# A change to a kernel

A Trainium2 kernel in Tile. Each change is traced through the code before it is run; then its result is given, and at the end why.

## The inputs

From the reference program:

~~~python
kernel_name = 'mk_cond_resid_d4_seqx_r4_77dd00'
~~~

The reference program's inputs, by name, type and shape:

~~~text
x: float32 [8, 256, 1024]
itok_B_0_7: int32 [8]
condB_coeff: float32 [8]
itok_B_3_7: int32 [8]
mask_Bx4096x4096_ik1: int32 [8, 1024, 1024]
L0_cond_W: float32 [1024, 1024]
L0_cond_Wr: float32 [8, 1024]
L0_cond_A: float32 [8, 16, 1024]
L0_cond_B: float32 [8, 1024, 16]
L1_cond_W: float32 [1024, 1024]
L1_cond_b: float32 [1024]
L2_cond_weight: float32 [8, 1024, 1024]
L3_cond_A: float32 [8, 1024, 16]
L3_cond_B: float32 [8, 16, 1024]
~~~

## The kernel

This version passes the check below.

~~~python
from contextlib import ExitStack
import concourse.bass as bass
import concourse.tile as tile
from concourse import mybir
from concourse.masks import make_identity
from concourse._compat import with_exitstack
F32 = mybir.dt.float32
FR = mybir.dt.float32r
I32 = mybir.dt.int32
AF = mybir.ActivationFunctionType
ALU = mybir.AluOpType
AX = mybir.AxisListType
P = 128
NB = 8
T = 256
N = 2 * T
K = 8
E = 8
R = 16
HI_AHEAD = 4
LO_AHEAD = 3
LOAD_AHEAD = 9
MERGE_AHEAD = 7
ADDED = 4
RAW_BUFS = 9
WARM = 10
LAGS = {("L1", 6, 1): 2, ("L1", 7, 0): 2, ("L1", 7, 1): 3, ("L2", 0, 0): 3, ("L2", 0, 1): 2}
@with_exitstack
def kernel_body(ctx: ExitStack, tc: tile.TileContext, x, lang, coeff, ids,
                           mask, w0, wr, la, lb, w1, b1, w2, a3, b3, out):
    nc = tc.nc
    PS = bass.MemoryType.PSUM
    ctx.enter_context(tc.manual_schedule())
    cst = ctx.enter_context(tc.tile_pool(name="cst", bufs=1))
    reg = ctx.enter_context(tc.tile_pool(name="reg", bufs=1))
    rawp = ctx.enter_context(tc.tile_pool(name="raw", bufs=RAW_BUFS))
    wp = ctx.enter_context(tc.tile_pool(name="w", bufs=4))
    l3p = ctx.enter_context(tc.tile_pool(name="l3", bufs=2))
    gp = ctx.enter_context(tc.tile_pool(name="g", bufs=1))
    ps = ctx.enter_context(tc.tile_pool(name="ps", bufs=2, space=PS))
    aux = ctx.enter_context(tc.tile_pool(name="aux", bufs=1, space=PS))
    dram = ctx.enter_context(tc.tile_pool(name="dram", bufs=1, space=bass.MemoryType.DRAM))
    f32 = lambda ap: ap.bitcast(F32)
    mm = nc.tensor.matmul
    copy = nc.scalar.copy
    def tt(o, a, b, op):
        nc.vector.tensor_tensor(o, a, b, op)
    def bank(n, name):
        return aux.tile([P, N], F32, tag=f"ax{n}", name=name)
    def region(n, name, shape, dtype):
        return reg.tile(shape, dtype, tag=f"r{n}", name=name)
    hl_tile = lambda n, name: region(n, name, [P, K, 2, 2, T], FR)
    wrs = cst.tile([P, K, 32], F32, name="wrs")
    zeros = gp.tile([P, N], F32, tag="lg", name="zeros", bufs=3)[:, :P]
    nc.vector.memset(zeros, 0.0)
    ident = cst.tile([P, P], F32, name="ident")
    make_identity(nc, ident)
    rev = cst.tile([P, 1, E], F32, name="rev")
    for e in range(E):
        nc.gpsimd.memset(rev[:, :, e:e + 1], float(E - e))
    sel = cst.tile([P, R], F32, name="sel")
    nc.vector.tensor_copy(sel, ident[:, :R])
    for g in range(1, 4):
        tt(sel, sel, ident[:, 32 * g:32 * g + R], ALU.add)
    sel4 = cst.tile([P, 192], FR, name="sel4")
    nc.vector.memset(f32(sel4), 0.0)
    nc.vector.tensor_copy(sel4[:, 64:128].rearrange("p (c r) -> p c r", r=R),
                          sel.rearrange("p (o r) -> p o r", o=1).to_broadcast([P, 4, R]))
    sel_of = [sel4[:, 64:192], sel4[:, 0:128]]
    low_a = cst.tile([P, 1], F32, name="low_a")
    low_r = cst.tile([P, 1], F32, name="low_r")
    for t, w in ((low_a, R), (low_r, 2 * R)):
        nc.vector.tensor_reduce(
            t, ident.rearrange("p (a b c) -> p a b c", b=2, c=w)[:, :, 1, :], AX.XY, ALU.add)
        nc.vector.tensor_scalar(t, t, -1.0, None, ALU.mult)
    lang_i = cst.tile([P, NB], I32, name="lang_i")
    c_sb = cst.tile([P, NB], F32, name="c_sb")
    ids_raw = cst.tile([1, NB], I32, name="ids_raw")
    b1_sb = cst.tile([P, K], F32, name="b1_sb")
    bias = cst.tile([P, NB // 2, E], F32, name="bias")
    c2 = cst.tile([P, NB], F32, name="c2")
    negc = cst.tile([P, NB], F32, name="negc")
    ids_sb = cst.tile([1, NB], I32, name="ids_sb")
    lang_f = cst.tile([P, NB], F32, name="lang_f")
    neg = cst.tile([1, NB], F32, name="neg")
    idf = cst.tile([1, NB], F32, name="idf")
    cst.tile([P, 8], F32, name="fill")
    lbs = [cst.tile([P, K * P], FR, name=f"lb{n}") for n in range(2)]
    def load_constants():
        nc.sync.dma_start(lang_i, lang.rearrange("(a b) -> a b", a=1).to_broadcast([P, NB]))
        nc.sync.dma_start(c_sb, coeff.rearrange("(a b) -> a b", a=1).to_broadcast([P, NB]))
        nc.sync.dma_start(ids_raw, ids.rearrange("(a b) -> a b", a=1))
        nc.sync.dma_start(b1_sb, b1)
    def constants():
        nc.vector.tensor_scalar(lang_f, lang_i, -1.0, float(E), ALU.mult, ALU.add)
        for b in range(2):
            r = slice(64 * b, 64 * b + 64)
            tt(bias[r], rev[r].to_broadcast([64, NB // 2, E]),
               lang_f[r].rearrange("p (q b o) -> p b q o", b=2, o=1)[:, b]
               .to_broadcast([64, NB // 2, E]), ALU.is_equal)
        nc.vector.tensor_scalar(bias, bias, 5.0, None, ALU.mult)
        nc.vector.tensor_scalar(c2, c_sb, 2.0, None, ALU.mult)
        nc.vector.tensor_scalar(negc, c_sb, -1.0, None, ALU.mult)
        nc.vector.tensor_scalar(neg, ids_raw, 0.0, float(E), ALU.is_lt, ALU.mult)
        tt(idf, ids_raw, neg, ALU.add)
        nc.vector.tensor_scalar(ids_sb, idf, 0.0, float(E - 1), ALU.max, ALU.min)
    adapters = {}
    def adapter(b):
        if b not in adapters:
            adapters[b] = nc.sync.value_load(ids_sb[0:1, b:b + 1], min_val=0, max_val=E - 1)
        return adapters[b]
    GA, GX, GC, GH = (None, None), (1, 2), (3, 1), (2, 3)
    slots = []
    items = []
    first = []
    def add_slot(slot, blocks):
        slots.append(slot)
        first.append(len(items))
        items.extend(blocks)
    L0_PRODUCTS = [("A11", "B11"), ("A12", "B21"), None, ("S1", "T1"), ("S4", "B22"),
                   ("S2", "T2"), ("S3", "T3"), ("A22", "T4")]
    for g in range(2):
        s = 0
        for pr in L0_PRODUCTS:
            for h in range(2):
                if pr is None:
                    quad = ("B12", "B22")[h]
                    add_slot(("L0", g, s, None), [("L0", g, quad, 0), ("L0", g, quad, 1)])
                else:
                    add_slot(("L0", g, s, None), [("L0", g, pr[1], h), ("L0", g, pr[0], h)])
                s += 1
        for q in (2 * g, 2 * g + 1):
            for m in range(K):
                for j in range(2):
                    add_slot(("L1", q, m, j), [("L1", q, m, j)])
            order = [(m, j) for m in range(K) for j in range(2)]
            if q == NB // 2 - 1:
                order[-6:] = [(m, j) for j in range(2) for m in range(K - 3, K)]
            for m, j in order:
                add_slot(("L2", q, m, j), [("L2", q, m, j)])
    units = [n for n, s in enumerate(slots) if s[0] != "L0"]
    pos = {slots[n]: i for i, n in enumerate(units)}
    def pair_of(g, j):
        return 2 * g + 1 - j
    X, G, W0, LA = {}, {}, {}, {}
    def quad(g, name):
        where = {"S1": "A21", "S2": "A11", "S3": "A21", "S4": "A12",
                 "T1": "B11", "T2": "B21", "T3": "B12", "T4": "B21"}.get(name, name)
        if where[0] == "A":
            return [W0[g, where, h] for h in range(2)]
        i, j = int(where[1]) - 1, int(where[2]) - 1
        return [X[g][:, j, 4 * i + 2 * h:4 * i + 2 * h + 2, :] for h in range(2)]
    raws, w1raw = {}, {}
    his, los = {}, {}
    def source(n):
        kind, q, m, j = items[n]
        if kind == "L0":
            return quad(q, m)[j]
        r = raws[n]
        return (f32(r) if kind == "L1" else r)
    def load_w0(g, name, h):
        i, j = int(name[1]) - 1, int(name[2]) - 1
        nc.sync.dma_start(W0[g, name, h], w0[i, 2 * j + h])
    def alloc_w0(g, name, h):
        W0[g, name, h] = rawp.tile([P, 2, 4 * P], F32, tag="raw", name=f"{name}{h}_{g}")
    def load_x(g, j, k0, k1):
        nc.sync.dma_start(X[g][:, j, k0:k1], x[pair_of(g, j)][:, k0:k1])
    def by_dma(q, m):
        return q % 2 == 0 and 2 * m < ADDED
    def load_unit(i):
        kind, q, m, j = slots[units[i]]
        n = first[units[i]]
        b = 2 * q + j
        if kind == "L1":
            if j == 0 and not by_dma(q, m):
                w = rawp.tile([P, K, P], F32, tag="w1", name=f"w1_{q}_{m}", bufs=2)
                nc.sync.dma_start(w, w1[m])
                w1raw[q, m] = w
            t = rawp.tile([P, K, P], I32, tag="raw", name=f"raw{n}")
            nc.sync.dma_start(t, mask[b, m])
        else:
            t = rawp.tile([P, K, P], F32, tag="raw", name=f"raw{n}")
            src = w2[bass.ds(adapter(b), 1), m]
            nc.sync.dma_start(t, src.rearrange("a p k c -> (a p) k c"))
        raws[n] = t
    def fold_block(t, eng=None):
        (eng or nc.gpsimd).tensor_tensor(t, t, ident, ALU.add)
    def fold_quad(t, h, eng=None):
        for k in range(2):
            c = (2 * h + k) * P
            fold_block(t[:, k, c:c + P], eng)
    folded = set()
    def fold(n):
        if n >= len(items) or n in folded:
            return
        folded.add(n)
        kind, q, m, j = items[n]
        if kind == "L2":
            fold_block(raws[n][:, m, :])
        elif kind == "L0" and m in ("A11", "A22"):
            fold_quad(W0[q, m, j], j)
    def merge_scale(n):
        _, q, m, j = items[n]
        b = 2 * q + j
        nc.scalar.activation(f32(raws[n]), raws[n], AF.Identity, bias=negc[:, b:b + 1],
                             scale=c2[:, b:b + 1])
    def merge_add(n):
        _, q, m, j = items[n]
        s = f32(raws[n])
        if by_dma(q, m):
            fold_block(s[:, m, :])
            nc.gpsimd.dma_start(s, w1[m], accum_op=ALU.add)
            return
        if j == 0:
            fold_block(w1raw[q, m][:, m, :])
        tt(s, s, w1raw[q, m], ALU.add)
    flat = lambda ap: ap.rearrange("p a b -> p (a b)")
    def prep_hi(n):
        if n not in his:
            his[n] = wp.tile([P, 1024], FR, tag="whi", name=f"whi{n}", bufs=HI_AHEAD + 1)
        return his[n]
    def prep_lo(n):
        if n not in los:
            los[n] = wp.tile([P, 1024], FR, tag="wlo", name=f"wlo{n}", bufs=LO_AHEAD + 1)
        return los[n]
    ready = dict(hi=4, lo=4)
    def highs(n):
        for i in range(ready["hi"], min(n + 1, len(items))):
            fold(i)
            copy(prep_hi(i), flat(source(i)))
        ready["hi"] = max(ready["hi"], n + 1)
    def lows(n):
        for i in range(ready["lo"], min(n + 1, len(items))):
            tt(prep_lo(i), flat(source(i)), f32(his[i]), ALU.subtract)
            if items[i][0] != "L0":
                raws.pop(i)
        ready["lo"] = max(ready["lo"], n + 1)
    pls = {}
    def logits(p):
        a, j = p // 2, 1 - p % 2
        if p == pair_of(1, 0):
            pls[p] = pls[p - 1][:, P:2 * P]
        else:
            pls[p] = bank(j, f"pl{p}")
        for k in range(K):
            for g in range(4):
                mm(pls[p][32 * g:32 * g + 32, :P], wrs[:, k, :],
                   X[a][:, j, k, g * P:(g + 1) * P], start=(k == 0), stop=(k == K - 1))
    gxs, routed = {}, {}
    def router(pairs):
        n4 = 4 * len(pairs)
        t = lambda nm, w: gp.tile([P, n4, w], F32, tag=nm, name=nm)
        lt = t("lt", 32)
        for i, p in enumerate(pairs):
            nc.vector.transpose(flat(lt[:, 4 * i:4 * i + 4]), pls.pop(p)[:, :P])
        lv = t("lv", E)
        np = len(pairs)
        tt(lv.rearrange("p (q n) e -> p q n e", q=np),
           lt.rearrange("p (q n) e -> p q n e", q=np)[:, :, :, :E],
           bias[:, pairs[0]:pairs[0] + np].rearrange("p q (o e) -> p q o e", o=1)
           .to_broadcast([P, np, 4, E]), ALU.add)
        revb = rev.to_broadcast([P, n4, E])
        def top(v, nm):
            mx = t(f"mx{nm}", 1)
            nc.vector.tensor_reduce(mx, v, AX.X, ALU.max)
            eq = t(f"eq{nm}", E)
            tt(eq, v, mx.to_broadcast([P, n4, E]), ALU.is_equal)
            tt(eq, eq, revb, ALU.mult)
            fi = t(f"fi{nm}", 1)
            nc.vector.tensor_reduce(fi, eq, AX.X, ALU.max)
            oh = t(f"oh{nm}", E)
            tt(oh, revb, fi.to_broadcast([P, n4, E]), ALU.is_equal)
            return mx, oh
        m1, oh1 = top(lv, "1")
        rest = t("rest", E)
        nc.vector.scalar_tensor_tensor(rest, oh1, -3.0e38, lv, ALU.mult, ALU.add)
        m2, oh2 = top(rest, "2")
        d = t("d", 1)
        tt(d, m2, m1, ALU.subtract)
        routed[tuple(pairs)] = lt, d, oh1, oh2
    def weigh(pairs):
        n4 = 4 * len(pairs)
        t = lambda nm, w: gp.tile([P, n4, w], F32, tag=nm, name=nm)
        lt, d, oh1, oh2 = routed.pop(tuple(pairs))
        ex = t("ex", 1)
        nc.scalar.activation(ex, d, AF.Exp)
        den = t("den", 1)
        nc.vector.tensor_scalar(den, ex, 1.0, 0.5, ALU.add, ALU.mult)
        wt1 = t("wt1", 1)
        nc.vector.reciprocal(wt1, den)
        wt2 = t("wt2", 1)
        tt(wt2, wt1, ex, ALU.mult)
        tt(oh1, oh1, wt1.to_broadcast([P, n4, E]), ALU.mult)
        tt(oh2, oh2, wt2.to_broadcast([P, n4, E]), ALU.mult)
        tt(lt[:, :, :E], oh1, oh2, ALU.add)
        for i, p in enumerate(pairs):
            gate4 = lt[:, 4 * i:4 * i + 4]
            if p == pair_of(0, 0):
                gxs[p] = gp.tile([P, 4 * E, R], F32, tag="lg", name=f"gx{p}", bufs=3)
                nc.vector.tensor_copy(gxs[p].rearrange("p (n e) r -> p n e r", n=4),
                                      gate4[:, :, :E].rearrange("p n (e o) -> p n e o", o=1)
                                      .to_broadcast([P, 4, E, R]))
                continue
            gxs[p] = gp.tile([P, P], F32, tag=f"gx{i}", name=f"gx{p}")
            nc.vector.transpose(gxs[p], flat(gate4))
    gts, gates, phs, by_expert = {}, {}, {}, {}
    def expand(p):
        by_expert[p] = dram.tile([E, N], F32, tag=f"gates{p}", name=f"gates{p}")
        gx = gxs.pop(p)
        for g in range(4):
            nc.sync.dma_start(by_expert[p][:, g * P:(g + 1) * P], gx[32 * g:32 * g + E])
    def gates_by_transpose(p):
        pg = bank(1 - p % 2, f"pg{p}")
        gx = gxs.pop(p)
        for n in range(4):
            nc.tensor.transpose(pg[:, n * P:(n + 1) * P],
                                gx[:, n * E:(n + 1) * E, :].rearrange("p e r -> p (e r)"),
                                ident)
        gts[p] = gp.tile([P, N], F32, tag="lg", name=f"gt{p}", bufs=3)
        copy(gts[p].rearrange("p (g n i) -> p n g i", g=4, n=4),
             pg.rearrange("p (n g i) -> p n g i", g=4, n=4))
    def gates_by_rank(p):
        gts[p] = gp.tile([P, N], F32, tag="lg", name=f"gt{p}", bufs=3)
        src = by_expert.pop(p).rearrange("e (o t) -> e o t", o=1).to_broadcast([E, R, N])
        nc.sync.dma_start(gts[p], src)
    def split_gates(key, gt):
        hi = gp.tile([P, N], FR, tag="ghi", name="ghi", bufs=2)
        lo = gp.tile([P, N], FR, tag="glo", name="glo", bufs=2)
        copy(hi, gt)
        tt(lo, gt, f32(hi), ALU.subtract)
        gates[key] = hi, lo
    def gate(p):
        tt(gts[p], phs.pop(p), gts[p], ALU.mult)
    def gate_difference(g):
        a, b = (gts.pop(pair_of(g, j)) for j in range(2))
        tt(a, a, b, ALU.subtract)
        split_gates(("diff", g), a)
    l3, l3b, l3raw, xts = {}, {}, {}, {}
    def load_l3(b):
        if b % 2 == 0:
            l3raw[b // 2] = rawp.tile([P, K * P], F32, tag="w1", name=f"a3raw{b}", bufs=2)
        half = slice(64 * (b % 2), 64 * (b % 2) + 64)
        nc.sync.dma_start(l3raw[b // 2][half],
                          a3[bass.ds(adapter(b), 1)].rearrange("a r o -> (a r) o"))
        bt = l3p.tile([P, K, 32], F32, tag="b3", name=f"b3_{b}")
        nc.sync.dma_start(bt, b3[bass.ds(adapter(b), 1)].rearrange("a p k r -> (a p) k r"))
        l3b[b] = bt
    def low_rows(t, low, whole):
        nc.vector.scalar_tensor_tensor(t, f32(t), low, whole, ALU.mult, ALU.add)
    def prep_l3(q):
        raw = l3raw.pop(q)
        at = l3p.tile([P, K * P], FR, tag="a3", name=f"a3_{q}", bufs=1)
        copy(at, raw)
        low_rows(at, low_a, raw)
        l3[q] = at
    pbs, prs, sums = {}, {}, {}
    fillers = []
    def proj_pair(q, n):
        pb = bank(n, f"pb{q}")
        for j in range(2):
            b = 2 * q + j
            for k in range(K):
                c = 32 * (k % 4)
                mm(pb[c:c + 32, j * T:(j + 1) * T], l3b[b][:, k, :], xts[b][:, k, :],
                   start=(k < 4), stop=(k >= 4))
        hi = gp.tile([P, N], FR, tag="lg", name=f"pbhi{q}", bufs=3)
        lo = gp.tile([P, N], FR, tag="lg", name=f"pblo{q}", bufs=3)
        copy(hi, pb)
        tt(lo, pb, f32(hi), ALU.subtract)
        prs[q] = hi, lo
    def rank_pair(q, n, banks):
        hi, lo = prs.pop(q)
        pr = bank(n, f"pr{q}")
        for j in range(2):
            ts = slice(j * T, (j + 1) * T)
            mm(pr[:, ts], sel_of[j], hi[:, ts], start=True, stop=False)
            mm(pr[:, ts], sel_of[j], lo[:, ts], start=False, stop=True)
        rt = l3p.tile([P, N], FR, tag="rt", name=f"rt{q}", bufs=1)
        copy(rt, pr)
        low_rows(rt, low_r, pr)
        for m in range(0, K, 2):
            n2 = [banks[(m + i) % len(banks)] for i in range(2)]
            fillers.append(lambda m=m, n2=n2: finish_pair(q, m, rt, n2))
    stores = []
    def finish_pair(q, m, rt, n):
        xt2 = xts[q, 2]
        for i in range(2):
            po = bank(n[i], f"pf{q}_{m + i}")
            mm(po, l3[q][:, (m + i) * P:(m + i + 1) * P], rt, start=True, stop=True)
            xs = xt2[:, :, m + i, :]
            tt(xs, po.rearrange("p (b t) -> p b t", b=2), xs, ALU.add)
        for j in range(2):
            stores.append(lambda b=2 * q + j, xt=xt2[:, j]: nc.sync.dma_start(
                out[b, :, m:m + 2, :], xt[:, m:m + 2, :]))
    def leave(b, m, po):
        xt = xts[b]
        xs = xt[:, m:m + 2, :].rearrange("p m t -> p (m t)")
        tt(xs, po, xs, ALU.add)
        stores.append(lambda: nc.sync.dma_start(out[b, :, m:m + 2, :], xt[:, m:m + 2, :]))
    def finish(b, m, rt, n):
        at = l3[b // 2]
        po = bank(n, f"pf{b}_{m}")
        for i in range(2):
            mm(po[:, i * T:(i + 1) * T], at[:, (m + i) * P:(m + i + 1) * P], rt, start=True,
               stop=True)
        leave(b, m, po)
    def fill(n=1):
        for _ in range(min(n, len(fillers))):
            fillers.pop(0)()
    def store():
        while stores:
            stores.pop(0)()
    def proj(b, h, n):
        if h == 0:
            pbs[b] = bank(n, f"pb{b}")
        last = b == NB - 1
        for k in range(4 * h, 4 * h + 4):
            if last and k == K - 1:
                continue
            g = k % 4
            mm(pbs[b][32 * g:32 * g + 32, :T], l3b[b][:, k, :], xts[b][:, k, :],
               start=(h == 0), stop=(h == 1 or last and k == 3))
        if h == 1:
            pb = pbs.pop(b)
            pr = bank(n + 2, f"pr{b}")
            prs[b] = pr
            if last:
                raw = gp.tile([P, T], F32, tag="lg", name="pbraw", bufs=3)
                copy(raw, pb[:, :T])
                sums[b] = lambda: mm(pr[:, :T], f32(sel_of[1]), raw, start=True, stop=False)
                return
            hi = gp.tile([P, T], FR, tag="lg", name=f"pbhi{b}", bufs=3)
            lo = gp.tile([P, T], FR, tag="lg", name=f"pblo{b}", bufs=3)
            copy(hi, pb[:, :T])
            tt(lo, pb[:, :T], f32(hi), ALU.subtract)
            def both():
                mm(pr[:, :T], sel_of[0], hi, start=True, stop=False)
                mm(pr[:, :T], sel_of[0], lo, start=False, stop=True)
            sums[b] = both
    def parts_of_rank(b):
        pr = prs.pop(b)[:, :T]
        rt = l3p.tile([P, T], FR, tag="rt1", name=f"rt{b}", bufs=2)
        copy(rt, pr)
        low_rows(rt, low_r, pr)
        return rt
    b3_last = wrs[:, :4, :].rearrange("p a b -> p (a b)")
    def last_block():
        nc.vector.memset(b3_last[:, :64], 0.0)
        nc.vector.tensor_copy(b3_last[:, 64:].rearrange("p (c r) -> p c r", r=R),
                              l3b[NB - 1][:, K - 1:, :R].to_broadcast([P, 4, R]))
    def rank(b):
        sums.pop(b)()
        rt = parts_of_rank(b)
        for m in range(0, K, 2):
            fillers.append(lambda m=m: finish(b, m, rt, (0, 2)[m // 2 % 2]))
    def high_run(po, hi, xhl, j, early=(), mid=()):
        for k in range(K):
            c = slice(k * P, (k + 1) * P)
            link(po, hi[:, c], xhl[:, k, j].rearrange("p h t -> p (h t)"), start=(k == 0),
                 stop=False)
            if k == 1:
                for f in early:
                    f()
        for f in mid:
            f()
    def low_run(po, lo, xhl, j, late=()):
        for k in range(K):
            c = slice(k * P, (k + 1) * P)
            link(po[:, :T], lo[:, c], xhl[:, k, j, 0, :], start=False, stop=(k == K - 1))
        for f in late:
            f()
    def three(po, hi, lo, xhl, j, mid):
        for k in range(K):
            c = slice(k * P, (k + 1) * P)
            for h in range(2):
                mm(po, hi[:, c], xhl[:, k, j, h, :], start=(k + h == 0), stop=False)
        for f in mid:
            f()
        for k in range(K):
            c = slice(k * P, (k + 1) * P)
            mm(po, lo[:, c], xhl[:, k, j, 0, :], start=False, stop=(k == K - 1))
    hls = {}
    summed = []
    done = []
    def evacuate(between=None):
        ready_now = summed[:]
        pairs = done[:]
        summed.clear()
        done.clear()
        for xs, hi, lo in ready_now:
            copy(hi, xs)
        out_of = []
        for po, b1c, xs, hi, lo in pairs:
            if po.shape[-1] == T:
                copy(xs, po)
                continue
            if b1c is None:
                copy(xs, po[:, :, T:])
            else:
                xs = gp.tile([P, 2, T], F32, tag="sum", name="sum", bufs=2)[:, :po.shape[1]]
                nc.scalar.activation(xs, po[:, :, T:], AF.Identity, bias=b1c)
                summed.append((xs, hi, lo))
            out_of.append((po, xs))
        for xs, hi, lo in ready_now:
            tt(lo, xs, f32(hi), ALU.subtract)
        for po, xs in out_of:
            tt(xs, po[:, :, :T], xs, ALU.add)
        if between:
            between()
    mms = {}
    la_w = {}
    def c_block(g, name, t):
        i = {"C11": 0, "U1": 1, "C21": 1, "W": 2, "C12": 2, "V": 3, "C22": 3}[name]
        return G[g][:, i, 2 * t:2 * t + 2, :]
    def chain(g, n):
        mms[g] = [ps.tile([P, 2, N], F32, tag="mm", name=f"mm{g}_{n}_{t}") for t in range(2)]
    def link(*args, **kw):
        mm(*args, skip_group_check=True, **kw)
    def product(s, g, kks, start=False, lora=None, mid=(), order=range(4)):
        n = first[slot_of[g, s]]
        w = [t.rearrange("p (k c) -> p k c", k=2) for t in (his[n + 1], los[n + 1])]
        v = [t.rearrange("p (k c) -> p k c", k=2) for t in (his[n], los[n])]
        out_of = lambda m: mms[g][m // 2][:, m % 2, :]
        if lora:
            for hi in (True, False):
                for m in range(4):
                    lora(m, out_of(m), hi)
        for i, m in enumerate(order):
            o = out_of(m)
            c = slice(m * P, (m + 1) * P)
            if i == 2:
                for f in mid:
                    f()
            for k in kks:
                link(o, w[0][:, k, c], v[0][:, k], start=(start and k == 0), stop=False)
                link(o, w[0][:, k, c], v[1][:, k], start=False, stop=False)
            for k in kks:
                link(o, w[1][:, k, c], v[0][:, k], start=False, stop=(k == 1))
    def experts(g, p, n, k, kk):
        if k == 0:
            phs[p] = bank(3 - p % 2, f"ph{p}")
        v = [t.rearrange("p (k c) -> p k c", k=2) for t in (his[n], los[n])]
        hi, lo = (t[:, k % 4, :] for t in la_w[g, k // 4])
        mm(phs[p], hi, v[0][:, kk], start=(k == 0), stop=False)
        mm(phs[p], hi, v[1][:, kk], start=False, stop=False)
        mm(phs[p], lo, v[0][:, kk], start=False, stop=(k == K - 1))
    def lora(p, w):
        def part(m, o, high=None, stop=False):
            hi, lo = gates[p]
            if high is not False:
                link(o, w[0](m), hi, start=False, stop=False)
                link(o, w[1](m), hi, start=False, stop=False)
            if not high:
                link(o, w[0](m), lo, start=False, stop=stop)
        return part
    def lb_half(i):
        return [lambda m, t=t: t[:, (4 * i + m) * P:(4 * i + m + 1) * P] for t in lbs]
    slot_of = {(s[1], s[2]): n for n, s in enumerate(slots) if s[0] == "L0"}
    def la_parts(g, k0, k1):
        h = k0 // 4
        if (g, h) not in la_w:
            la_w[g, h] = [gp.tile([P, 4, P], FR, tag=tag, name=f"la{tag}", bufs=2)
                          for tag in ("ghi", "glo")]
        k = slice(k0 - 4 * h, k1 - 4 * h)
        raw = LA[g][:, k0:k1]
        hi, lo = la_w[g, h]
        copy(hi[:, k], raw)
        tt(lo[:, k], raw, f32(hi[:, k]), ALU.subtract)
    def sub(g, o, a, b, h):
        q = [flat(quad(g, n)[h]) for n in (o, a, b)]
        tt(q[0], q[1], q[2], ALU.subtract)
    def split_c(p, i):
        g = p // 2
        q, t = divmod(i, 2)
        src = c_block(g, f"C{q + 1}{2 - p % 2}", t).rearrange("p k (j t) -> p k j t", j=2)
        if i == 0:
            hls["L1", p] = hl_tile(GH[g], f"hl1_{p}")
        hl = hls["L1", p][:, 2 * i:2 * i + 2]
        copy(hl[:, :, :, 0, :], src)
        tt(hl[:, :, :, 1, :], src, f32(hl[:, :, :, 0, :]), ALU.subtract)
    def l0_works(g):
        p0, p1 = pair_of(g, 0), pair_of(g, 1)
        w = {}
        def at(s, *fs):
            w.setdefault(s, []).extend(fs)
        def add(name, h, src):
            nc.gpsimd.dma_start(quad(g, name)[h], src, accum_op=ALU.add)
        def s1_add(h):
            fold_quad(quad(g, "S1")[h], h)
            add("S1", h, w0[1, 2 + h])
        def s3_add(h):
            t = quad(g, "S3")[h]
            copy(flat(t), flat(quad(g, "S2")[h]))
            fold_quad(t, h)
            add("S3", h, w0[1, 2 + h])
        def s4_add(h):
            copy(flat(quad(g, "S4")[h]), flat(quad(g, "S2")[h]))
            add("S4", h, w0[0, 2 + h])
        def less(h, name, j, i):
            t = flat(quad(g, name)[h])
            nc.scalar.mul(t, t, -1.0)
            add(name, h, x[pair_of(g, j)][:, 4 * i + 2 * h:4 * i + 2 * h + 2])
        def both(f, *args):
            return [lambda h=h: f(h, *args) for h in range(2)]
        def subs(o, a, b):
            return [lambda h=h: sub(g, o, a, b, h) for h in range(2)]
        def lb_parts():
            copy(lbs[0], lb_raw)
            tt(lbs[1], lb_raw, f32(lbs[0]), ALU.subtract)
        if g == 0:
            at(1, constants, *both(s1_add))
            at(2, *both(less, "T1", 1, 0), lambda: router([p0]))
            at(3, lambda: weigh([p0]), lb_parts, lambda: sub(0, "S2", "A11", "S1", 0))
            at(4, *both(s4_add), lambda: gate(p0))
        else:
            at(0, *both(s1_add))
            at(1, *both(less, "T1", 1, 0))
            at(3, *subs("S2", "A11", "S1"))
            at(4, *both(s4_add), lambda: gate(p0))
        at(-5 if g else 4, lambda: split_gates(p0, gts[p0]))
        if g == 0:
            at(5, lambda: weigh([p1]), lambda: expand(p1))
        else:
            at(1, lambda: router([p1, p0]))
            at(2, lambda: weigh([p1, p0]), lambda: expand(p0), lambda: expand(p1))
            at(3, lambda: gates_by_rank(p0))
        at(6, lambda: gates_by_rank(p1))
        at(4 if g else 6, *both(less, "T3", 1, 1))
        t2 = subs("T2", "T1", "B22")
        at(7, t2[0], *both(s3_add))
        at(-8, lambda: gate(p1))
        at(8, lambda: split_gates(p1, gts[p1]), t2[1])
        at(10, lambda: gate_difference(g))
        for h in range(2):
            at(9 + h, lambda h=h: add("T4", h, x[p0][:, 4 + 2 * h:6 + 2 * h]))
        for i in range(4):
            at(12 + i, lambda i=i: split_c(p1, i))
        return w
    def l0_evacuate(g, s):
        for t in range(2):
            c = lambda name: c_block(g, name, t)
            m = mms[g][t] if g in mms else None
            if s == 2:
                copy(c("U1"), m)
            elif s == 6:
                copy(c("C11"), m)
            elif s == 8:
                tt(c("V"), m, c("U1"), ALU.add)
            elif s == 10:
                tt(c("W"), m, c("U1"), ALU.add)
            elif s == 12:
                tt(c("C12"), m, c("W"), ALU.add)
            elif s == 14:
                tt(c("C22"), m, c("V"), ALU.add)
            elif s == 16:
                tt(c("C21"), m, c("U1"), ALU.add)
    def l0_mids(g):
        p0, p1 = pair_of(g, 0), pair_of(g, 1)
        if g == 0:
            return {3: lambda: logits(p1), -3: lambda: [gates_by_transpose(p0), router([p1]),
                                                        sub(0, "S2", "A11", "S1", 1)]}
        mids = {0: lambda: [logits(p1), logits(p0), proj_pair(1, 0)],
                1: lambda: rank_pair(1, 1, (0, 1))}
        mids.update({s: lambda: fill(1) for s in (3, 4, 5, 7)})
        return mids
    def l0_main(g, s):
        p0, p1 = pair_of(g, 0), pair_of(g, 1)
        n = first[slot_of[g, s]]
        mids = l0_mids(g)
        mid = [mids.get(s, lambda: None)]
        if s in (0, 6, 10):
            chain(g, s)
        if s == 4 or s == 5:
            for h in range(2):
                for kk in range(2):
                    experts(g, p1, n + h, 4 * (s - 4) + 2 * h + kk, kk)
                if h == 0:
                    mid[0]()
            if s == 5:
                part = lora(p0, lb_half(0))
                for m in range(4):
                    part(m, mms[g][m // 2][:, m % 2, :], stop=True)
        else:
            loras = {9: (p1, 0), 13: (p1, 1), 15: (("diff", g), 1)}
            if s < 4:
                for kk in range(2):
                    experts(g, p0, n, 2 * s + kk, kk)
            part = lora(loras[s][0], lb_half(loras[s][1])) if s in loras else None
            product(s, g, range(2), start=(s in (0, 6, 10)), lora=part, mid=mid)
        if s:
            mids.get(-s, lambda: None)()
    def l0_slot(n):
        _, g, s, _ = slots[n]
        f = first[n]
        store()
        if s >= 7:
            load_unit(64 * g + s - 7)
        w = works[g]
        if s == 0 and g:
            G[g] = region(GC[g], f"c{g}", [P, 4, 4, N], F32)
        evacuate()
        l0_evacuate(g, s)
        if (g, s) == (0, 0):
            head()
        for work in w.get(-s, []) if s else []:
            work()
        if (g, s) == (0, 1):
            highs(5)
            lows(5)
            la_parts(0, 4, 8)
        highs(f + HI_AHEAD)
        fold(f + HI_AHEAD + 1)
        fold(f + HI_AHEAD + 2)
        lows(f + LO_AHEAD)
        for work in w.get(s, []):
            work()
        for u in merges.get(n, []):
            merge_add(u)
        if g or s > 1:
            l0_main(g, s)
        for u in merges.get(n + 1, []):
            merge_scale(u)
    def head():
        chain(0, 0)
        for s in range(2):
            v, w = 2 * s, 2 * s + 1
            def high(i, k, c0=0, c1=512):
                c = slice(512 * k + c0, 512 * k + c1)
                copy(prep_hi(i)[:, c], flat(source(i))[:, c])
            def low(i, k, c0=0, c1=512):
                c = slice(512 * k + c0, 512 * k + c1)
                tt(prep_lo(i)[:, c], flat(source(i))[:, c], f32(his[i])[:, c], ALU.subtract)
            for k in range(2):
                m = 2 * s + k
                block = W0[0, "A11", s][:, k, m * P:(m + 1) * P]
                high(v, k)
                order = [i for i in range(4) if i != m] + [m]
                rest = [(0, m * P), (m * P + P, 512)]
                if m == 0:
                    rest = [(P, 3 * P), (3 * P, 512)]
                rest = [c for c in rest if c[0] < c[1]]
                for c in rest:
                    high(w, k, *c)
                low(v, k)
                fold_block(block)
                high(w, k, m * P, m * P + P)
                for c in rest:
                    low(w, k, *c)
                low(w, k, m * P, m * P + P)
                la_parts(0, m, m + 1)
                if m == 3:
                    logits(1)
                    highs(4)
                product(s, 0, [k], start=(s == 0), order=order)
                experts(0, 1, v, m, k)
            folded.update((v, w))
    pos_tile = {}
    low_runs = []
    def is_joint(kind, q, m, u):
        return u < 10 if (q == 3 and kind == "L2") else (m < K - 1 or kind == "L2")
    def main(n):
        kind, q, m, j = slots[n]
        u = (pos[slots[n]]) % 16
        f = first[n]
        hi, lo = his.pop(f), los.pop(f)
        early, mid, late = [], [], []
        last = n == len(slots) - 1
        joint = is_joint(kind, q, m, u)
        h = u % 2 if joint else 0
        if h == 0:
            pos_tile[0] = ps.tile([P, 2, N], F32, tag="mm", name=f"po{n}")
        po = pos_tile[0][:, h, :]
        xh = hls[kind, q]
        if kind == "L1":
            if u == 0:
                hls["L2", q] = hl_tile(GX[q // 2], f"hl2_{q}")
        else:
            if u == 0:
                i = 2 - 2 * (q % 2)
                xt2 = G[q // 2][:, i:i + 2].rearrange(
                    "p j a (b t) -> p j (a b) t", b=2)
                xts[q, 2] = xt2
                xts[2 * q], xts[2 * q + 1] = xt2[:, 0], xt2[:, 1]
            if q % 2:
                if u == 1:
                    mid = [lambda: proj_pair(q - 1, 2)]
                if u == 3:
                    mid = [lambda: rank_pair(q - 1, 3, (2, 3, 0, 1))]
                if u in (5, 7):
                    mid = [lambda: fill(2)]
            if q == 3:
                b = NB - 1
                if u == 13:
                    mid = [lambda: proj(b - 1, 0, 0), lambda: proj(b - 1, 1, 0),
                           lambda: proj(b, 0, 1)]
                if u == 14:
                    early = [lambda: rank(b - 1)]
                    mid = [lambda: fill(2)]
        if last:
            po = po[:, :T]
            three(po, hi, lo, xh, j, mid=[lambda: proj(NB - 1, 1, 1), fill])
        else:
            high_run(po, hi, xh, j, early=early, mid=mid)
            low_runs.append(lambda: low_run(po, lo, xh, j, late=late))
        if joint and u % 2 == 0:
            return
        while low_runs:
            low_runs.pop(0)()
        js = slice(0, 2) if joint else slice(j, j + 1)
        po = pos_tile[0] if joint else pos_tile[0][:, :1, :]
        if last:
            po = po[:, :, :T]
        if kind == "L1":
            x2 = hls["L2", q][:, m, js]
            done.append((po, b1_sb[:, m:m + 1], None, x2[:, :, 0, :], x2[:, :, 1, :]))
        else:
            done.append((po, None, xts[q, 2][:, js, m, :], None, None))
    def side(n):
        kind, q, m, j = slots[n]
        if kind == "L1":
            return
        u = pos[slots[n]] % 16
        b = 2 * q
        if q % 2 == 0:
            if u < 2:
                load_l3(b + u)
            if u == 5:
                prep_l3(q)
            if u in (2, 5, 8, 11):
                split_c(q + 1, u // 3)
            return
        l, p = ((9, 10), (11, 12)) if q == 1 else ((4, 5), (9, 10))
        if u in l:
            load_l3(b + u - l[0])
        if u == p[1]:
            prep_l3(q)
        if q == 3 and u == p[1] + 1:
            last_block()
        if q == 1:
            if u == 0:
                X[1] = region(GX[1], "x1", [P, 2, K, N], F32)
            if u in (1, 3, 5, 7):
                k = 4 * (u // 2 % 2)
                load_x(1, u // 4, k, k + 4)
            if u == 10:
                LA[1] = place_la(2)
                nc.sync.dma_start(LA[1], la)
            if u in (14, 15):
                la_parts(1, 4 * (u - 14), 4 * (u - 14) + 4)
    def unit_slot(n):
        kind, q, m, j = slots[n]
        f = first[n]
        i = pos[slots[n]]
        g, ahead = divmod(i + LOAD_AHEAD, 64)
        if g == q // 2:
            load_unit(i + LOAD_AHEAD)
        elif g == 1 and ahead < 8:
            name, h = W0_LOADS[ahead]
            alloc_w0(1, name, h)
            load_w0(1, name, h)
        store()
        lag = LAGS.get((kind, m, j), 1)
        bulk = [lambda u=u: merge_add(u) for u in merges.get(n, [])]
        low = lambda: lows(f + LO_AHEAD + 1 - lag)
        behind = i % 2 and is_joint(kind, q, m, i % 16)
        if not behind:
            bulk.append(low)
        urgent = (m, kind) in ((0, "L1"), (0, "L2"), (K - 1, "L2"))
        if (kind, m, j) == ("L1", 0, 0):
            l0_evacuate(q // 2, 16) if q % 2 == 0 else None
        evacuate(bulk.pop(0) if bulk and not urgent else None)
        highs(f + HI_AHEAD)
        for work in bulk:
            work()
        fold(f + HI_AHEAD + 1)
        fold(f + HI_AHEAD + 2)
        side(n)
        main(n)
        if behind:
            low()
        for u in merges.get(n + 1, []):
            merge_scale(u)
    merges = {}
    for q in range(NB // 2):
        n0 = slots.index(("L1", q, 0, 0))
        M = MERGE_AHEAD
        for u in range(2 * K):
            n = n0 + (u - M if u < M else (u - M) * 12 // (2 * K - M))
            merges.setdefault(n, []).append(first[n0 + u])
    W0_LOADS = [(name, h) for name in ("A11", "A21", "A12", "A22") for h in range(2)]
    warm = bank(3, "warm")
    for n in range(WARM):
        mm(warm[:, :P], zeros, zeros, start=True, stop=True)
    X[0] = region(GX[0], "x0", [P, 2, K, N], F32)
    G[0] = region(GC[0], "c0", [P, 4, 4, N], F32)
    def place_la(i):
        return G[0][:, i, 0:2].rearrange("p a (b c) -> p (a b) c", c=P)
    LA[0] = place_la(0)
    lb_raw = G[0][:, 3, 0:2].rearrange("p a t -> p (a t)")
    for name, h in W0_LOADS:
        alloc_w0(0, name, h)
    for h in range(2):
        for k in range(2):
            m = 2 * h + k
            load_x(0, 0, m, m + 1)
            nc.sync.dma_start(W0[0, "A11", h][:, k], w0[0, h][:, k])
            if m % 2 == 0:
                k0, k1 = m, m + 2
                nc.sync.dma_start(LA[0][:, k0:k1], la[:, k0:k1])
    load_x(0, 0, 4, 6)
    load_x(0, 0, 6, 8)
    nc.sync.dma_start(wrs, wr)
    load_w0(0, "A12", 0)
    nc.sync.dma_start(LA[0][:, 4:8], la[:, 4:8])
    load_w0(0, "A12", 1)
    load_constants()
    for h in range(2):
        load_w0(0, "A21", h)
    load_x(0, 1, 0, 4)
    load_x(0, 1, 4, 8)
    nc.sync.dma_start(lb_raw, lb)
    for h in range(2):
        load_w0(0, "A22", h)
    works = [l0_works(g) for g in range(2)]
    for n in range(len(slots)):
        (l0_slot if slots[n][0] == "L0" else unit_slot)(n)
    evacuate()
    b = NB - 1
    at, xt = l3[b // 2], xts[b]
    sums.pop(b)()
    fill()
    store()
    mm(prs[b][:, :T], b3_last, xt[:, K - 1, :], start=False, stop=True)
    ends = [ps.tile([P, 2, N], F32, tag="mm", name=f"ends{i}") for i in range(2)]
    by_act = (K - 2, K - 1)
    place = {m: ends[0][:, i, :T] for i, m in enumerate(by_act)}
    for m in by_act:
        mm(place[m], ident, xt[:, m, :], start=True, stop=False)
    leave = [bank(n, f"po{b}_{n}") for n in (0, 1, 2)]
    half = lambda t, i: t[:, i * T:(i + 1) * T]
    place.update({0: half(leave[0], 0), 1: ends[1][:, 0, :T], 2: half(leave[1], 0),
                  3: half(leave[1], 1), 4: half(leave[2], 0), 5: half(leave[2], 1)})
    rt = parts_of_rank(b)
    for m in (0, 1, *by_act, 2, 3, 4, 5):
        mm(place[m], at[:, m * P:(m + 1) * P], rt, start=(m not in by_act), stop=True)
    def take(m0, m1, out_of, queue):
        xs = xt[:, m0:m1, :].rearrange("p m t -> p (m t)")
        tt(xs, out_of, xs, ALU.add)
        queue.dma_start(out[b, :, m0:m1, :], xt[:, m0:m1, :])
    take(0, 1, place[0], nc.sync)
    take(1, 2, place[1], nc.sync)
    for m in by_act:
        copy(xt[:, m, :], place[m])
    nc.scalar.dma_start(out[b, :, K - 2:K, :], xt[:, K - 2:K, :])
    take(2, 4, leave[1], nc.sync)
    take(4, 6, leave[2], nc.scalar)
def kernel(x, itok_B_0_7, condB_coeff, itok_B_3_7, mask_Bx4096x4096_ik1, L0_cond_W,
           L0_cond_Wr, L0_cond_A, L0_cond_B, L1_cond_W, L1_cond_b, L2_cond_weight,
           L3_cond_A, L3_cond_B):
    import numpy as np
    import concourse.bacc as bacc
    from concourse.bass_utils import run_bass_kernel_spmd
    def blocks(w):
        w = np.asarray(w)
        lead = w.shape[:-2]
        n = len(lead)
        w = w.reshape(*lead, K, P, K, P)
        return w.transpose(*range(n), n, n + 3, n + 2, n + 1)
    def quarter(w):
        out = np.zeros((*w.shape[:-1], 32), w.dtype)
        out[..., :w.shape[-1]] = w
        return out
    x = np.asarray(x)
    mk = np.asarray(mask_Bx4096x4096_ik1).reshape(NB, K, P, K, P)
    ins = {
        "x": x.reshape(NB // 2, 2 * T, K, P).transpose(0, 3, 2, 1),
        "lang": np.asarray(itok_B_0_7),
        "coeff": np.asarray(condB_coeff),
        "ids": np.asarray(itok_B_3_7),
        "mask": mk.transpose(0, 3, 2, 1, 4),
        "w0": np.asarray(L0_cond_W).reshape(2, 4 * P, K // 2, 2, P).transpose(0, 2, 4, 3, 1),
        "wr": quarter(np.asarray(L0_cond_Wr).reshape(E, K, P).transpose(2, 1, 0)),
        "la": np.asarray(L0_cond_A).reshape(E * R, K, P).transpose(2, 1, 0),
        "lb": np.asarray(L0_cond_B).transpose(0, 2, 1).reshape(E * R, K * P),
        "w1": blocks(L1_cond_W),
        "b1": np.asarray(L1_cond_b).reshape(K, P).T,
        "w2": blocks(L2_cond_weight),
        "a3": np.tile(np.asarray(L3_cond_A).transpose(0, 2, 1), (1, 4, 1)),
        "b3": quarter(np.asarray(L3_cond_B).reshape(E, R, K, P).transpose(0, 3, 2, 1)),
    }
    nc = bacc.Bacc("TRN2", target_bir_lowering=False, num_devices=1,
                   dynamic_dma_scratch_size=1024)
    arrays, args = {}, []
    for name, a in ins.items():
        a = np.ascontiguousarray(a)
        arrays[f"in_{name}"] = a
        args.append(nc.dram_tensor(f"in_{name}", a.shape, mybir.dt.from_np(a.dtype),
                                   kind="ExternalInput").ap())
    args.append(nc.dram_tensor("out_0", (NB, P, K, T), F32, kind="ExternalOutput").ap())
    with tile.TileContext(nc) as tc:
        kernel_body(tc, *args)
    r = run_bass_kernel_spmd(nc, [arrays], core_ids=[0])
    o = r.results[0]["out_0"]
    return np.ascontiguousarray(o.transpose(0, 3, 2, 1).reshape(NB, T, K * P))
~~~

## The check

Each version is built for the chip and then run in the instruction-level simulator with its race detector on. The run must end, and the outputs must be finite and agree with the reference within bounds. A version can fail by a data race, a semaphore race, a deadlock, NaN or inf, wrong values, a read of memory that it has not written, or a refusal by the build. The simulator fills memory that was never written with NaN and refuses most reads of bytes that still belong to an earlier tile. Tile gives a tile its slot at its first write; tiles of one tag take their slots in the order in which the code first writes them, while other ready work may be reordered; a deadlock over slots is found when the kernel is built. The race detector takes semaphore waits and drains, with what follows from them, as order. Queue order serves between TensorE's matmuls and transposes, except in the row-tile case below; on another engine it does not order a compute instruction's write after an earlier compute instruction's read, whatever the distance. It also counts as data races, when nothing orders them, two engines on one PSUM bank and 32-partition quadrant, reads included; two matmuls from different row tiles of one tiling mode into one bank and quadrant; and two Pool instructions in which different Q7 cores both read or both write the same 16 partitions, the cores being counted from each operand's start partition. A wait on an engine's compute instruction covers its earlier compute instructions. Most reads of SBUF or PSUM bytes last written under another tensor's name are refused, padding included.

## Change 1, to the kernel above

~~~diff
--- before.py
+++ after.py
@@ -453,20 +453,21 @@
         rt = parts_of_rank(b)
         for m in range(0, K, 2):
             fillers.append(lambda m=m: finish(b, m, rt, (0, 2)[m // 2 % 2]))
-    def high_run(po, hi, xhl, j, early=(), mid=()):
+    def high_run(po, hi, xhl, j, early=(), mid=(), first=True):
         for k in range(K):
             c = slice(k * P, (k + 1) * P)
-            link(po, hi[:, c], xhl[:, k, j].rearrange("p h t -> p (h t)"), start=(k == 0),
-                 stop=False)
+            link(po, hi[:, c], xhl[:, k, j].rearrange("p h t -> p (h t)"),
+                 start=(first and k == 0), stop=(not first and k == K - 1))
             if k == 1:
                 for f in early:
                     f()
         for f in mid:
             f()
-    def low_run(po, lo, xhl, j, late=()):
+    def low_run(po, lo, xhl, j, late=(), first=False):
         for k in range(K):
             c = slice(k * P, (k + 1) * P)
-            link(po[:, :T], lo[:, c], xhl[:, k, j, 0, :], start=False, stop=(k == K - 1))
+            link(po[:, :T], lo[:, c], xhl[:, k, j, 0, :], start=(first and k == 0),
+                 stop=(not first and k == K - 1))
         for f in late:
             f()
     def three(po, hi, lo, xhl, j, mid):
@@ -756,8 +757,13 @@
             folded.update((v, w))
     pos_tile = {}
     low_runs = []
+    high_runs = []
     def is_joint(kind, q, m, u):
         return u < 10 if (q == 3 and kind == "L2") else (m < K - 1 or kind == "L2")
+    def turned(kind, q, m, j, u):
+        if is_joint(kind, q, m, u):
+            return m % 2 == 1 if kind == "L1" else m % 2 == 0 and 0 < m < K - 1
+        return j == 0 if kind == "L1" else u == 11
     def main(n):
         kind, q, m, j = slots[n]
         u = (pos[slots[n]]) % 16
@@ -799,6 +805,12 @@
         if last:
             po = po[:, :T]
             three(po, hi, lo, xh, j, mid=[lambda: proj(NB - 1, 1, 1), fill])
+        elif turned(kind, q, m, j, u):
+            low_run(po, lo, xh, j, late=late, first=True)
+            high_runs.append(lambda: high_run(po, hi, xh, j, early=early, first=False))
+            if h or not joint:
+                for f in mid:
+                    f()
         else:
             high_run(po, hi, xh, j, early=early, mid=mid)
             low_runs.append(lambda: low_run(po, lo, xh, j, late=late))
@@ -806,6 +818,8 @@
             return
         while low_runs:
             low_runs.pop(0)()
+        while high_runs:
+            high_runs.pop(0)()
         js = slice(0, 2) if joint else slice(j, j + 1)
         po = pos_tile[0] if joint else pos_tile[0][:, :1, :]
         if last:
~~~

### Trace

1. The diff, in order.
- `high_run` gains `first=True`. `start` becomes `first and k == 0`, and `stop` becomes `not first and k == K - 1`.
- `low_run` gains `first=False`, with the same two flag rules. It writes `po[:, :T]`, half of a 2 KiB bank.
- A list `high_runs` and a predicate `turned` are added.
- `main` gains a branch: `low_run(..., first=True)` now, `high_run(..., first=False)` queued, and `mid` run only when `h or not joint`.
- The queued highs are drained after `low_runs`.
The buffers touched are PSUM tag `mm` (2 slots of two banks), SBUF tag `whi` (5 slots) and `wlo` (4 slots).

2. Default calls. With `first=True`, `high_run` starts at k=0 and never stops, as before. With `first=False`, `low_run` never starts and stops at k=7, as before. Units that are not turned keep their flags.

3. Which units are turned? L1 joint units have m=0..6, and the turned ones are m=1, 3, 5, at u=2,3, 6,7 and 10,11. L1 m=7 is not joint, and only j=0 (u=14) is turned. L2 joint: m=2, 4, 6. For q=3 only u<10 is joint, so m=2 and 4 are turned there. The reordered tail is (5,0),(6,0),(7,0),(5,1),(6,1),(7,1), so u=11 is (6,0). The last slot has u=15 and takes `three` first. In the joint range both units of a pair share m, so a pair is never half turned.

4. Is the accumulation right when the narrow run comes first? `po` is `pos_tile[0][:, h, :]`, 512 fp32, exactly one bank. The low k=0 matmul starts and writes columns 0..255 on all 128 partitions. The Trainium skill's page on PSUM says such a start clears the written bits of the whole bank over the quadrants written, whichever columns it writes. Columns 256..511 therefore have clear bits. The high k=0 matmul, without start, adds in columns 0..255 and overwrites in 256..511; k=1..7 add everywhere. The sums equal the old ones up to rounding order. Stale data in the upper half is overwritten, not added. Closed.

5. Could the h=1 start wipe h=0? A joint pair runs low h0, low h1, high h0, high h1. Two groups are then open, but h0 and h1 are different banks of the tile, and the zero region is one bank. `mid` matmuls go to `aux` banks. Closed. `link` carries `skip_group_check=True`, so a half-width start followed by the wide run is not refused as a group mismatch; the old code already had groups of unequal width, but with the wide run first.

6. Does the evacuation read early? At even u the function returns before the drain. At odd u, `while high_runs` empties the list before `done.append`. A non-joint turned unit drains in its own call. The lambdas bind `po`, `hi`, `xh` and `j` as locals of one `main` call, so no late binding mixes two units. The tile read in `evacuate` is complete, and its wait on PE covers the last high matmul.

7. The held `hi` buffer. Take an L1 pair with items f and f+1. In slot f, `highs(f + HI_AHEAD)` writes hi(f+4), so f..f+4 fill the five slots. In slot f+1 the line `highs(f + HI_AHEAD)` writes hi(f+5), and this stands ahead of `main`, where the queued read of hi(f) is now issued. Formerly hi(f) was read in slot f. The copy on ScalarE therefore needs a release that comes from later-written PE work. Is that a cycle?

8. What PE needs before finishing high h0 in slot f+1: lo(f) and lo(f+1), hi(f), the `xh` region and its PSUM tile.
- lo(f+1) is made no later than slot f, where `lows(f + LO_AHEAD + 1 - lag)` reaches at least f+1 even at lag 3; at lag 1 it is made several slots earlier.
- `xh` for L1 comes from `split_c` well ahead. For L2 the last piece (m=7, j=1) is written by `evacuate` at u=1, and the first turned L2 unit is u=4.
- The PSUM tile of two pairs ago is emptied by the `evacuate` of slot f-2.
None of these is a ScalarE instruction after the hi(f+5) copy. ScalarE stalls, PE goes on, hi(f) is released and the copy follows. The slots are given at first write and in written order, f+5 after f+4, so no later `whi` tile jumps ahead.

9. `mid` within that window. On turned pairs a `mid` occurs only at L2 u=5 of odd q: `fill(2)`, two `finish_pair` calls ahead of the queued highs. They read `rt`, copied in ScalarE work written at u=3, and `l3[q-1]`, made in the previous pair. They use banks 2, 3 and then 0, 1. Banks 2 and 3 last held pb and pr, whose readers were written at u=1 and u=3. Banks 0 and 1 hold older work. The `tt` on VectorE that follows is not awaited by PE before the highs. The loop does not close here either.

10. `lo` buffers. At odd joint slots `low()` comes after `main`, and writes lo(f+4) over lo(f), now read one slot earlier than before. At even slots lo(f+3) takes the slot of lo(f-1), read in the previous slot. Both have slack.

11. Dropped `mid`, `early` or `late`? An even joint turned unit drops its `mid`, but joint `mid`s stand only at u=1, 3, 5, 7. `early` is set only at q=3, u=14, which is not turned. Nothing is lost.

12. Regions. hl2, hl1 and X tiles change hands at pair ends, where m=7 in L2 is not turned. L1 u=14 drains in its own slot, so no queued read crosses into a successor tile. WAR on `whi` between PE and ScalarE is ordered by the tile release.

13. Weighing. The riskiest new access is the read of hi(f) queued past the request for hi(f+5). It stays acyclic because PE's path to that read depends on no later ScalarE work. The residual risk is a slot deadlock if the manual order cannot let PE run ahead of that copy; the printed lines do not force that. The arithmetic rests on the bank-wide clearing of step 4. A pass is the likelier forecast, with a slot deadlock as the alternative.

Verdict before the run: it passes the check (chance of passing: 69 in 100).

### Result

The version passed the check. It also gave the right result on a Trainium2 chip.

## Why change 1 passed

A near version produced NaN or inf:

~~~text
output 0 (8, 256, 1024): relative error nan (under 2e-2 is asked for); farthest at (6, 0, 512): nan for -2.0190725326538086; 131072 of 2097152 elements are not finite
~~~

From that version to this one:

~~~diff
--- before.py
+++ after.py
@@ -764,5 +764,5 @@
         if is_joint(kind, q, m, u):
             return m % 2 == 1 if kind == "L1" else m % 2 == 0 and 0 < m < K - 1
-        return j == 0 if kind == "L1" else m < K - 1 and j == 1
+        return j == 0 if kind == "L1" else u == 11
     def main(n):
         kind, q, m, j = slots[n]
~~~

The easiest break was the order between `early` and `mid`. At q=3, u=14, `early` holds `rank(b - 1)`, which appends four `finish` closures for b=6 (m=0, 2, 4, 6), and `mid` holds `fill(2)`. In an unturned unit `high_run` calls `early` after k=1 and `mid` after its loop, so two closures run there, one in the `mid` of `three`, and one in the closing `fill()`: four.

The turned branch calls `mid` directly and leaves `early` to the queued `high_run`. The near version's `m < K - 1 and j == 1` turns u=13 and u=14. At u=14 `fill(2)` then finds an empty list, and `min(n, len(fillers))` makes it a silent no-op. Only m=0 and m=2 are finished later. Columns 512 to 1023 of batch 6 are never stored: 256 × 512 = 131072 elements, the message's count, with (6, 0, 512) among them. Unwritten output stays NaN.

Here `u == 11` picks a unit with neither `early` nor `mid`. The rule comes from the code.

The narrow-first arithmetic rests on the Trainium skill's PSUM page: a start clears the written bits of the whole bank on the quadrants written, so the first matmul of the later wide run overwrites columns 256 to 511 and adds in the rest, and its other matmuls add everywhere.

The trace in hindsight. The forecast was right. Step 11 decided it, with step 3: `early` exists only at q=3, u=14, and `turned` leaves that unit alone. Step 11 asked only whether a callback is dropped; it did not say that the turned branch swaps `mid` ahead of `early`, the hazard that the near version met. Step 4 closed the other real risk, the half-width start. Step 12 is wrong in a detail: the `hl1` region changes hands inside a pair, not at its end (`split_c(q + 1, u // 3)` from u=2 of L2 for even q, and `X[1]` from u=1 of L2 for q=1). The last reader of `hl1`, L1 u=15, is not turned, so the step's conclusion holds. Step 13's open doubt, a slot deadlock from reading hi(f) after the request for hi(f+5), is settled by the build, and the chip run confirms the result.

To carry over. When a branch moves callbacks to new points, check for each unit that takes it whether one callback fills a list that another drains, and count the drains left; a drain bounded by `min(n, len(fillers))` skips work silently.
